# A change to a kernel

A Trainium2 kernel in raw Bass. Each change is traced through the code before it is run; then its result is given, and at the end why.

## The inputs

From the reference program:

~~~python
kernel_name = 'mk_seq_preln_d2_jaxref_r8_2521b6'
~~~

The reference program's inputs, by name, type and shape:

~~~text
L0_attn_x: float32 [2, 1024, 128]
L0_attn_w_qkv: float32 [384, 128]
L0_attn_w_proj: float32 [128, 128]
L0_attn_b_proj: float32 [128]
L0_attn_w_dwc: float32 [128, 3]
L0_attn_b_dwc: float32 [128]
L0_ffn_router_w: float32 [8, 128]
L0_ffn_w1: float32 [8, 128, 512]
L0_ffn_w2: float32 [8, 512, 128]
L1_attn_Wa: float32 [128, 128]
L1_attn_Wx: float32 [128, 128]
L1_attn_ba: float32 [128]
L1_attn_bx: float32 [128]
L1_attn_Lam: float32 [128]
L1_ffn_router_scale: float32 [128]
L1_ffn_router_w: float32 [128, 8]
L1_ffn_gating_w: float32 [8, 2, 256, 128]
L1_ffn_linear_w: float32 [8, 256, 128]
L1_ffn_per_expert_scale: float32 [8]
~~~

## The kernel

This version passes the check below. Parts that the changes do not touch are left out, as marked.

~~~python
import concourse.bass as bass
from concourse import mybir
from contextlib import ExitStack
BATCH, SEQ, CH = 2, 1024, 128
TOKENS = BATCH * SEQ
P = 128
TILES = TOKENS // P
TG = 4
GROUPS = TILES // TG
GT = TG * P
BT = TILES // BATCH
BG = GROUPS // BATCH
# ... lines 13 to 17 left out
EXPERTS, TOP = 8, 2
HID0, HID1 = 512, 256
SLOT_TILES = TOKENS * TOP // P + EXPERTS - 1
PEEL, STEPS = 3, 6
ROUNDS = (SLOT_TILES - PEEL - 1) // STEPS
# ... lines 23 to 25 left out
DUMP_TILES = SLOT_TILES - TOKENS * TOP // P + 1
# ... lines 27 to 29 left out
CHUNK = 1024
WCOLS = EXPERTS * (HID0 + HID0 + 2 * HID1 + HID1)
CHUNKS = WCOLS // CHUNK
LOW_POOL = 5
CHUNKS0 = EXPERTS * 2 * HID0 // CHUNK
# ... lines 35 to 37 left out
def two_layers(nc, x, wqkv, wproj, cols, rows, wpack, wa, wx, out, upto=99):
# ... lines 39 to 46 left out
    with ctx:
# ... lines 48 to 53 left out
        XNT = sb("XNT", [P, GROUPS, GT])
        BQ = sb("BQ", [P, 2, GROUPS, GT])
# ... lines 56 to 77 left out
        PAD = sb("PAD", [P, XW])
        IOTA8 = sb("IOTA8", [P, EXPERTS])
        EBASE = sb("EBASE", [P, EXPERTS])
        JIDX = sb("JIDX", [P, SLOT_TILES])
# ... lines 82 to 110 left out
        TE = sb("TE", [P, 2, SLOT_TILES * EXPERTS])
        TR = sb("TR", [P, 3, SLOT_TILES])
        TBL = sb("TBL", [P, 2, 2, SLOT_TILES], i32)
# ... lines 114 to 116 left out
        META = sb("META", [P, 2, SLOT_TILES, 2])
# ... lines 118 to 133 left out
        def part(c, low):
            at = (c if c < CHUNKS0 else c - CHUNKS0) * CHUNK
            if at < UP_COLS:
                at += low * UP_COLS
                return W[:, at:at + CHUNK]
            pairs = W[:, 2 * at:2 * (at + CHUNK)].rearrange("p (n two c) -> p n two c", two=2, c=CH)
            return pairs[:, :, low, :]
        def chunk(c):
            at = (c if c < CHUNKS0 else c - CHUNKS0) * CHUNK
# ... lines 143 to 145 left out
        names = """x0 x1 x2 x3 wqkv wproj small wawx const dest wraw0 wraw1 whi wlo dumped out
# ... lines 147 to 151 left out
        for n in """stats aggr ve rstd norm xs0 xs1 xs2 xt xh xl h1 gel h ht hh hl y ys yo0 yo1 yo2
# ... lines 153 to 161 left out
        def tile(c, i):
            return c if i is None else i * STEPS + c
        def column(c, i):
            return slice(c, c + 1) if i is None else bass.ds(i * STEPS + c, 1)
        def dma_count(c, i):
            return 16 * (c // 3 + 1) if i is None else (i * (STEPS // 3) + (c // 3 + 1)) * 16
        def pipeline(engine, step):
            for c in range(PEEL):
                step(c, None)
            with engine.Fori(0, ROUNDS) as i:
                for c in range(PEEL, PEEL + STEPS):
                    step(c, i)
            for c in range(LAST, SLOT_TILES):
                step(c, None)
        def sp_ffn(sp, l):
            B, RB = l * SLOT_TILES, l * 16 * (SLOT_TILES // 3)
            sp.wait_ge(s[f"padrow_{l}"], 1)
            for e in range(EXPERTS):
                r = sp.value_load(CNTI[0:1, l, 0, e:e + 1], min_val=e * REG, max_val=e * REG + TOKENS)
                sp.dma_start(slots_d[l][bass.ds(r, P), :], PAD[:, :]).then_inc(s[f"pads_{l}"], 16)
            sp.wait_ge(s[f"table_{l}"], 1)
            sp.wait_ge(s[f"scat_{l}"], 16 * TILES * TOP)
            sp.wait_ge(s[f"pads_{l}"], 16 * EXPERTS)
            def load(c, i):
                row = sp.value_load(TBL[0:1, l, 0, column(c, i)], min_val=0, max_val=XROWS - P)
                if c >= 3:
                    sp.wait_ge(s["meta"], tile(c, i) + (B - 2))
                sp.dma_start(XS[c % 3][:, :], slots_d[l][bass.ds(row, P), :]).then_inc(s[f"xs{c % 3}"], 16)
            pipeline(sp, load)
            for u in range(3):
                sp.wait_ge(s[f"yo{u}"], RB + 16 * (SLOT_TILES // 3))
            for g in range(GROUPS):
                for k in range(TOP):
                    r0 = k * TOKENS + g * GT
                    sp.dma_start(BQ[:, k, g].rearrange("p (t c) -> p t c", t=TG),
                                 ys_d[l][r0:r0 + GT, :].rearrange("(t p) c -> p t c", p=P)
                                 ).then_inc(s[f"yl{g}_{l}"], 16)
        @block.sync
        def _(sp):
            for g in range(GROUPS):
                sp.dma_start(X[:, g * TG:(g + 1) * TG, :], x_v[:, g * TG:(g + 1) * TG, :]
                             ).then_inc(s[f"x{g}"], 16)
                if g == 0:
                    sp.dma_start(WQKV[:, :], wqkv).then_inc(s["wqkv"], 16)
            def weights(first, end):
                for c in range(first, end):
                    if c >= 2:
                        sp.wait_ge(s["whi"], c - 1)
# ... lines 210 to 221 stand in the diff
            if upto >= 4:
                weights(CHUNKS0 + 2, CHUNKS)
            if upto >= 5:
                sp_ffn(sp, 1)
            if upto < 4:
                sp.wait_ge(s["wawx"], 32)
            done = {1: "x1a", 2: "x1a", 3: "res_0", 4: "xc"}.get(upto, "res_1")
            for g in range(GROUPS):
                sp.wait_ge(s[done], g + 1)
                sp.dma_start(out_v[:, g * TG:(g + 1) * TG, :], X[:, g * TG:(g + 1) * TG, :]
                             ).then_inc(s["out"], 16)
            sp.wait_ge(s["out"], 16 * GROUPS)
        def pool_rstd(pool, l, g):
            sl = slice(g * TG, (g + 1) * TG)
            pool.wait_ge(s["ve"], l * GROUPS + g + 1)
            nc.gpsimd.tensor_tensor(RSTD[:, l, sl], VE[:, l, sl], NEGHALF[:, :], ALU.pow
                                    ).then_inc(s["rstd"], 1)
        def pool_rms(pool, b):
            sl = slice(b * BT, (b + 1) * BT)
            pool.wait_ge(s["mse_1"], b + 1)
            nc.gpsimd.tensor_tensor(RSTD[:, 4, sl], VE[:, 4, sl],
                                    NEGHALF[:, 0:1].to_broadcast([P, BT]), ALU.pow).then_inc(s["rms_1"], 1)
        def pool_scatter(pool, l, b, tiles):
            pool.wait_ge(s[f"slot_{l}"], b + 1)
            pool.wait_ge(s[f"row_{l}"], b + 1)
            pool.wait_ge(s[f"copy_{l}"], b + 1)
            for t in range(b * BT + tiles.start, b * BT + tiles.stop):
                for k in range(TOP):
                    nc.gpsimd.indirect_dma_start(
                        slots_d[l][:, :], bass.IndirectOffsetOnAxis(SL[:, l, t, k:k + 1], 0),
                        PB[:, k, t, :], None, bounds_check=XROWS - 1, oob_is_err=False
                    ).then_inc(s[f"scat_{l}"], 16)
        def pool_ffn(pool, l):
            B, RB = l * SLOT_TILES, l * 16 * (SLOT_TILES // 3)
            def send(c, i):
                if c >= 3:
                    pool.wait_ge(s[f"yo{c % 3}"], dma_count(c - 3, i) + RB)
                pool.sem_inc(s["ysfree"], 1)
                pool.wait_ge(s["yrow"], tile(c, i) + (B + 1))
                pool.sem_inc(s["sent"], 1)
                nc.gpsimd.indirect_dma_start(
                    ys_d[l][:, :], bass.IndirectOffsetOnAxis(YROW[c % 3][:, :], 0),
                    YS[c % 3][:, :], None, bounds_check=TOP * TOKENS - 1, oob_is_err=False
                ).then_inc(s[f"yo{c % 3}"], 16)
            pipeline(pool, send)
        def pool_sum(pool, l, g):
            pool.wait_ge(s[f"yl{g}_{l}"], 16 * TOP)
            nc.gpsimd.tensor_tensor(Q[:, g], Q[:, g], K[:, g], ALU.add).then_inc(s[f"sum_{l}"], 1)
        @block.gpsimd
        def _(pool):
            g_ = nc.gpsimd
            c = [0]
            def const(ins, wait=True):
                c[0] += 1
                ins.then_inc(s["const"], 1)
                if wait:
                    pool.wait_ge(s["const"], c[0])
            const(g_.memset(NEGHALF[:, :], -0.5), False)
            const(g_.memset(ONES[:, :], 1.0), False)
            const(g_.memset(IDENT[:, :], 0.0), False)
            const(g_.memset(NLOWER[:, :], -1.0), False)
            const(g_.memset(RESET[:, :, :], 1.0), False)
            const(g_.memset(HEADM[:, :], 1.0), False)
            const(g_.memset(PAD[:, :], 0.0))
            const(g_.affine_select(out=IDENT[:, :], in_=IDENT[:, :], compare_op=ALU.not_equal, fill=1.0,
                                   base=0, pattern=[[-1, P]], channel_multiplier=1), False)
            const(g_.affine_select(out=NLOWER[:, :], in_=NLOWER[:, :], compare_op=ALU.is_ge, fill=0.0,
                                   base=0, pattern=[[-1, P]], channel_multiplier=1), False)
            const(g_.memset(RESET[:, :, 0:1], 0.0), False)
            hm = HEADM[:, :].rearrange("p (h d) -> p h d", d=HD)
            const(g_.affine_select(out=hm, in_=hm, compare_op=ALU.is_ge, fill=0.0,
                                   base=0, pattern=[[-HD, HEADS], [0, HD]], channel_multiplier=1))
            const(g_.affine_select(out=hm, in_=hm, compare_op=ALU.is_ge, fill=0.0,
                                   base=HD - 1, pattern=[[HD, HEADS], [0, HD]], channel_multiplier=-1), False)
            const(g_.memset(PAD[:, CH:CH + 1], float(NO_ROW)), False)
            for b in range(BATCH):
                const(g_.memset(O[:, b, 0:1], 0.0), False)
                const(g_.memset(O[:, b, SEQ + 1:SEQ + 2], 0.0), False)
            const(g_.memset(EPSC[:, :], FOCUS_EPS), False)
            const(g_.iota(IOTA8[:, :], pattern=[[1, EXPERTS]], base=0, channel_multiplier=0,
                          allow_small_or_imprecise_dtypes=True), False)
            const(g_.iota(EBASE[:, :], pattern=[[REG, EXPERTS]], base=0, channel_multiplier=0,
                          allow_small_or_imprecise_dtypes=True), False)
            const(g_.iota(JIDX[:, :], pattern=[[1, SLOT_TILES]], base=0, channel_multiplier=0,
                          allow_small_or_imprecise_dtypes=True))
            assert c[0] == NC_TOTAL, c[0]
            for g in range(GROUPS):
                pool_rstd(pool, 0, g)
            wl = [0]
            def low(n, end=LOW_POOL):
                for _ in range(n):
                    k = wl[0]
                    if k >= end:
                        return
                    wl[0] += 1
                    pool.wait_ge(s["whi"], k + 1)
                    g_.tensor_tensor(part(k, 1), chunk(k), part(k, 0).bitcast(f32), ALU.subtract
                                     ).then_inc(s["wlo"], 1)
            pool.wait_ge(s["bias"], 1)
            for g in range(GROUPS):
                pool.wait_ge(s["norm"], TG * (g + 1))
                g_.tensor_tensor(X[:, g * TG:(g + 1) * TG, :], X[:, g * TG:(g + 1) * TG, :],
                                 BIAS[:, 0:CH].unsqueeze(1).to_broadcast([P, TG, CH]), ALU.add
                                 ).then_inc(s["xb"], 1)
                low(1)
            if upto < 2:
                low(CHUNKS0)
            if upto >= 2:
                pool_rstd(pool, 1, 0)
                pool_rstd(pool, 1, 1)
                pool.wait_ge(s["o"], GROUPS)
                g_.iota(PB[:, :, :, CH:CH + 1].rearrange("p k t a -> p k (t a)"),
                        pattern=[[TOKENS, TOP], [P, TILES]], base=0, channel_multiplier=1,
                        allow_small_or_imprecise_dtypes=True).then_inc(s["dest"], 1)
                low(1)
                pool.wait_ge(s["dest"], 1)
                pool_scatter(pool, 0, 0, range(0, 2))
                pool_rstd(pool, 1, 2)
                pool_rstd(pool, 1, 3)
                pool_scatter(pool, 0, 0, range(2, BT))
                pool_scatter(pool, 0, 1, range(BT))
            if upto >= 3:
                pool_ffn(pool, 0)
                if upto == 3:
                    for g in range(GROUPS):
                        pool_sum(pool, 0, g)
            if upto >= 4:
                for b in range(BATCH):
                    for g in range(b * BG, (b + 1) * BG):
# ... lines 351 to 363 stand in the diff
                pool_scatter(pool, 1, 0, range(2, 3))
                pool_rms(pool, 1)
                pool_scatter(pool, 1, 0, range(3, BT))
                pool_scatter(pool, 1, 1, range(BT))
                pool_ffn(pool, 1)
                for g in range(GROUPS):
                    pool_sum(pool, 1, g)
        def act_copy(act, dst, src, sm):
            nc.scalar.activation(dst, src, ACT.Copy).then_inc(s[sm], 1)
        def act_turned(act, l, g):
            act.wait_ge(s[f"nT_ps_{l}"], g + 1)
            act_copy(act, XNT[:, g], turn_bank[l][g][:, :], f"nT_{l}")
        def act_second(act, l, b):
            sl = slice(b * BT, (b + 1) * BT)
            act.wait_ge(s["norm"], (2 * l + 1) * TILES + BT * (b + 1))
            act_copy(act, PB[:, 1, sl, 0:CH], PB[:, 0, sl, 0:CH], f"copy_{l}")
        def act_exps(act, l, b):
            sl = slice(b * BT, (b + 1) * BT)
            act.wait_ge(s[f"exps_{l}"], b + 1)
            nc.scalar.activation(EX[:, l, sl], EX[:, l, sl], ACT.Exp).then_inc(s[f"ex_{l}"], 1)
        def act_ffn(act, l):
            B, RB = l * SLOT_TILES, l * 16 * (SLOT_TILES // 3)
            F = HID0 if l == 0 else HID1
            def first(c, i):
                act.wait_ge(s["xt"], tile(c, i) + (B + 1))
                act_copy(act, XH[c % 3][:, :], bank[0][:, 0:P], "xh")
            def gelu(c, i):
                act.wait_ge(s["h1"], tile(c, i) + (B + 1))
                if l == 0:
                    nc.scalar.activation(H[c % 3][:, :], bank[1 + c % 3][:, :], ACT.Gelu).then_inc(s["gel"], 1)
                else:
                    nc.scalar.activation(G0[c % 3][:, :], bank[1 + c % 3][:, 0:F], ACT.Gelu_apprx_tanh
                                         ).then_inc(s["gel"], 1)
            def high(c, i):
                act.wait_ge(s["ht"], tile(c, i) + (B + 1))
                act_copy(act, HH[c % 3][:, 0:F], bank[4 + c % 2][:, 0:F], "hh")
            def weigh_low(c, i):
                act.wait_ge(s["y"], tile(c, i) + (B + 1))
                act.wait_ge(s["ysfree"], tile(c, i) + (B + 1))
                nc.scalar.activation(YS[c % 3][:, :], bank[6 + c % 2][:, CH:2 * CH], ACT.Copy,
                                     scale=META[:, l, column(c, i), 1]).then_inc(s["ylo"], 1)
            def step(c, i):
                if c + 1 < SLOT_TILES:
                    first(c + 1, i)
                if c >= 3:
                    weigh_low(c - 3, i)
                gelu(c, i)
                if c >= 1:
                    high(c - 1, i)
            first(0, None)
            pipeline(act, step)
            weigh_low(SLOT_TILES - 3, None)
            high(SLOT_TILES - 1, None)
            weigh_low(SLOT_TILES - 2, None)
            weigh_low(SLOT_TILES - 1, None)
        @block.scalar
        def _(act):
# ... lines 421 to 427 left out
            def high(n, end=CHUNKS0):
                for _ in range(n):
                    k = wh[0]
                    if k >= end:
                        return
                    wh[0] += 1
                    act.wait_ge(s[f"wraw{k % 2}"], 16 * (k // 2 + 1))
                    act_copy(act, part(k, 0), chunk(k), "whi")
            act.wait_ge(s["bias_ps"], 1)
            act_copy(act, BIAS[:, :], bank[7][:, 0:CH + EXPERTS], "bias")
            def turned(g):
                act.wait_ge(s["xnT_ps"], g + 1)
                act_copy(act, XNT[:, g], bank[g % 2][:, :], "xnT")
            def squares(g):
                act.wait_ge(s["k"], g + 1)
                a_.activation(K[:, g], bank[2][:, :], ACT.Relu).then_inc(s["rk"], 1)
                act.wait_ge(s["rk"], g + 1)
                if g >= 2:
                    act.wait_ge(s["k3"], g - 1)
                a_.activation(SQ[:, 1, g % 2], K[:, g], ACT.Square, bias=EPSC[:, :]).then_inc(s["k2"], 1)
                act.wait_ge(s["q"], g + 1)
                a_.activation(Q[:, g], bank[4][:, :], ACT.Relu).then_inc(s["rq"], 1)
                act.wait_ge(s["rq"], g + 1)
                if g >= 2:
                    act.wait_ge(s["q3"], g - 1)
                a_.activation(SQ[:, 0, g % 2], Q[:, g], ACT.Square, bias=EPSC[:, :]).then_inc(s["q2"], 1)
            def attention_out(g):
                act.wait_ge(s["oT_ps"], g + 1)
                act_copy(act, O[:, g // 2, 1 + (g % 2) * GT:1 + (g % 2 + 1) * GT], v_bank[g][:, :],
                         "o")
            turned(0)
            for g in range(GROUPS):
                if g + 1 < GROUPS:
                    turned(g + 1)
                squares(g)
                if g < 2:
                    high(1)
            high(1)
            attention_out(0)
            attention_out(1)
            high(1)
            attention_out(2)
            high(1)
            attention_out(3)
            if upto < 2:
                high(CHUNKS0)
            if upto >= 2:
                act_turned(act, 0, 0)
# ... lines 476 to 481 stand in the diff
                act_exps(act, 0, 1)
                high(CHUNKS0)
                a_.activation(WARM[:, 0:1], EPSC[:, :], ACT.Gelu)
            if upto >= 3:
                act_ffn(act, 0)
            if upto >= 4:
                act.wait_ge(s["y"], SLOT_TILES)
# ... lines 489 to 497 stand in the diff
                                  bias=COLS[:, C_BA:C_BA + 1]).then_inc(s["r"], 1)
                    act.wait_ge(s["i_ps"], g + 1)
                    a_.activation(K[:, g], bank[4 + g % 2][:, :], ACT.Sigmoid,
                                  bias=COLS[:, C_BX:C_BX + 1]).then_inc(s["i"], 1)
                def decay(groups):
# ... lines 503 to 526 stand in the diff
                act_exps(act, 1, 1)
                high(CHUNKS, CHUNKS)
                a_.activation(WARM[:, 1:2], EPSC[:, :], ACT.Gelu_apprx_tanh)
                act_ffn(act, 1)
        def transposes(pe, dst, src, g, ln, sm_out):
            for t in range(TG):
                if ln is not None:
                    pe.wait_ge(s["norm"], ln * TILES + g * TG + t + 1)
                last = nc.tensor.transpose(dst[:, t * P:(t + 1) * P], src(t), IDENT[:, :])
            last.then_inc(s[sm_out], 1)
        def pe_turn(pe, l, g):
            if l == 1 and g >= 2:
                pe.wait_ge(s["nT_1"], g - 1)
            transposes(pe, turn_bank[l][g], lambda t: PB[:, 0, g * TG + t, 0:CH], g, 2 * l + 1, f"nT_ps_{l}")
        def pe_logits(pe, l, b):
            if l == 1:
                pe.wait_ge(s["rsc"], 1)
            rw = COLS[:, C_R0:C_R0 + EXPERTS] if l == 0 else RSC[:, :]
            for g in range(b * BG, (b + 1) * BG):
                pe.wait_ge(s[f"nT_{l}"], g + 1)
                for t in range(TG):
                    at = ((g % BG) * TG + t) * EXPERTS
                    last = nc.tensor.matmul(logit_bank[l][b][:, at:at + EXPERTS], XNT[:, g, t * P:(t + 1) * P],
                                            rw, start=True, stop=True)
            last.then_inc(s[f"logit_ps_{l}"], 1)
        def pe_rank(pe, l, b):
            pe.wait_ge(s[f"sel_{l}"], b + 1)
            o = rank_bank[l][b][:, 0:BT * EXPERTS].rearrange("p (t e) -> p t e", e=EXPERTS)
            nc.tensor.matmul(o, NLOWER[:, :], M[:, l, b].rearrange("p e t -> p t e"), start=True, stop=False)
            last = nc.tensor.matmul(o, ONES[:, :], MC[:, l, b].rearrange("p e t -> p t e"), start=False, stop=(b == 0))
            if b == 1:
                before = MC[:, l, 0, :, BT - 1]
                nc.tensor.matmul(o, ONES[:, :], before.unsqueeze(1).to_broadcast([P, BT, EXPERTS]),
                                 start=False, stop=True)
                n = rank_bank[l][b][:, BT * EXPERTS:(BT + 1) * EXPERTS]
                nc.tensor.matmul(n, ONES[:, :], before, start=True, stop=False)
                last = nc.tensor.matmul(n, ONES[:, :], MC[:, l, 1, :, BT - 1], start=False, stop=True)
            last.then_inc(s[f"rank_ps_{l}"], 1)
        def pe_ffn(pe, l):
            B, RB = l * SLOT_TILES, l * 16 * (SLOT_TILES // 3)
            F = HID0 if l == 0 else HID1
            up_h, up_l = (W[:, i * UP_COLS:(i + 1) * UP_COLS].rearrange("p (e n) -> p e n", e=EXPERTS)
                          for i in range(2))
            dn = W[:, 2 * UP_COLS:2 * UP_COLS + 2 * EXPERTS * F].rearrange("p (e k n) -> p e k n", e=EXPERTS, n=2 * CH)
            held = [pe.alloc_register(f"expert{u}_{l}") for u in range(3)]
            def fetch(c, i):
                pe.reg_load(held[c % 3], TBL[0:1, l, 1, column(c, i)])
            def expert(c):
# ... lines 575 to 596 left out
            def down(c, i):
                e = expert(c)
                pe.wait_ge(s["hl"], tile(c, i) + (B + 1))
                if c >= 2:
                    pe.wait_ge(s["ys"], tile(c, i) + (B - 1))
# ... lines 602 to 611 left out
            def step(c, i):
                if c + 1 < SLOT_TILES:
                    xpose(c + 1, i)
                else:
                    pe.wait_ge(s["xl"], B + SLOT_TILES)
# ... lines 617 to 621 left out
                if c + 1 < SLOT_TILES:
# ... lines 623 to 627 left out
            hxpose(SLOT_TILES - 1, None)
            down(SLOT_TILES - 2, None)
            down(SLOT_TILES - 1, None)
        @block.tensor
        def _(pe):
            mm = nc.tensor.matmul
            pe.wait_ge(s["const"], NC_TOTAL)
# ... lines 635 to 674 left out
            def attend(g):
                pe.wait_ge(s["kvb"], 2 * (g // 2 + 1))
                pe.wait_ge(s["q3"], g + 1)
                pe.wait_ge(s["rk"], GROUPS)
                pe.wait_ge(s["rq"], GROUPS)
                pe.wait_ge(s["xnT"], GROUPS)
# ... lines 681 to 687 left out
            def turn_out(g):
                pe.wait_ge(s["ot"], g + 1)
                pe.wait_ge(s["vr"], GROUPS - 1 + g % 2)
# ... lines 691 to 693 left out
            def output(g):
                pe.wait_ge(s["o"], 2 * (g // 2) + 2)
                pe.wait_ge(s["wk"], 3)
                pe.wait_ge(s["xnT"], GROUPS)
                if g >= 2:
                    pe.wait_ge(s["x1a"], g - 1)
                    if upto >= 2:
                        pe.wait_ge(s["nT_0"], g - 1)
                b, first = g // 2, (g % 2) * GT
                for t in range(TG):
                    for k in range(3):
                        at = first + t * P + k
                        last = mm(bank[g % 2][:, t * P:(t + 1) * P], O[:, b, at:at + P], WK[:, k, :],
                                  start=(k == 0), stop=(k == 2))
                last.then_inc(s["proj"], 1)
            turn(0)
            turn(1)
            project(0)
            turn(2)
            project(1)
            kv_sum(0)
            turn(3)
            project(2)
            kv_sum(1)
            project(3)
            attend(0)
            attend(1)
            kv_sum(2)
            turn_out(0)
            turn_out(1)
            kv_sum(3)
            output(0)
            output(1)
            attend(2)
            attend(3)
            turn_out(2)
            turn_out(3)
            if upto >= 2:
                pe_turn(pe, 0, 0)
                pe_turn(pe, 0, 1)
                pe_logits(pe, 0, 0)
            output(2)
            if upto >= 2:
                pe_rank(pe, 0, 0)
            output(3)
            if upto >= 2:
                pe_turn(pe, 0, 2)
                pe_turn(pe, 0, 3)
                pe_logits(pe, 0, 1)
                pe_rank(pe, 0, 1)
            if upto >= 3:
# ... lines 745 to 762 stand in the diff
                        pe.wait_ge(s["xc"], g - 1)
# ... lines 764 to 779 stand in the diff
                pe_rank(pe, 1, 1)
                pe_ffn(pe, 1)
        def ln_stats(v, l, g, src):
            for t in range(g * TG, (g + 1) * TG):
                nc.vector.bn_stats(ST[:, l, t], src(t)).then_inc(s["stats"], 1)
            for t in range(g * TG, (g + 1) * TG):
                v.wait_ge(s["stats"], l * TILES + t + 1)
                nc.vector.bn_aggr(MV[:, l, t], ST[:, l, t]).then_inc(s["aggr"], 1)
            v.wait_ge(s["aggr"], l * TILES + TG * (g + 1))
            sl = slice(g * TG, (g + 1) * TG)
            nc.vector.tensor_scalar_add(VE[:, l, sl], MV[:, l, sl, 1], LN_EPS).then_inc(s["ve"], 1)
        def ln_norm(v, l, g, src, dst):
            v.wait_ge(s["rstd"], l * GROUPS + g + 1)
            for t in range(g * TG, (g + 1) * TG):
                nc.vector.tensor_scalar(dst(t), src(t), MV[:, l, t, 0:1], RSTD[:, l, t:t + 1],
                                        ALU.subtract, ALU.mult).then_inc(s["norm"], 1)
        def dve_mse(v, b):
            sl = slice(b * BT, (b + 1) * BT)
            v.wait_ge(s["rstd"], 3 * GROUPS + BG * (b + 1))
            ve = VE[:, 4, sl]
            nc.vector.tensor_tensor(ve, MV[:, 3, sl, 1], RSTD[:, 3, sl], ALU.mult).then_inc(s["msq"], 1)
            v.wait_ge(s["msq"], 2 * b + 1)
            nc.vector.tensor_tensor(ve, ve, RSTD[:, 3, sl], ALU.mult).then_inc(s["msq"], 1)
            v.wait_ge(s["msq"], 2 * b + 2)
            nc.vector.tensor_scalar_add(ve, ve, RMS_EPS).then_inc(s["mse_1"], 1)
        def dve_route(v, l, b, chain):
            V = nc.vector
            sl = slice(b * BT, (b + 1) * BT)
            def link(ins):
                chain[0] += 1
                ins.then_inc(s[f"chain_{l}"], 1)
                v.wait_ge(s[f"chain_{l}"], chain[0])
            def plain(ins):
                chain[0] += 1
                ins.then_inc(s[f"chain_{l}"], 1)
            logit = logit_bank[l][b][:, 0:BT * EXPERTS].rearrange("p (t e) -> p t e", e=EXPERTS)
            v.wait_ge(s[f"logit_ps_{l}"], b + 1)
            V.tensor_copy(LG[:, l, sl], logit).then_inc(s[f"lg_{l}"], 1)
            v.wait_ge(s[f"lg_{l}"], b + 1)
            for t in range(b * BT, (b + 1) * BT):
                plain(V.max(V8[:, l, t], LG[:, l, t]))
            v.wait_ge(s[f"chain_{l}"], chain[0])
            for t in range(b * BT, (b + 1) * BT):
                plain(V.max_index(I8[:, l, t], V8[:, l, t], LG[:, l, t]))
            v.wait_ge(s[f"chain_{l}"], chain[0])
            link(V.tensor_copy(IF[:, l, sl], I8[:, l, sl, 0:TOP]))
            full = [P, BT, TOP, EXPERTS]
            link(V.tensor_tensor(OH[:, l, sl], IOTA8[:, :].unsqueeze(1).unsqueeze(1).to_broadcast(full),
# ... lines 828 to 890 left out
        def dve_table(v, l, chain):
# ... lines 892 to 903 left out
            full = [P, SLOT_TILES, EXPERTS]
# ... lines 905 to 915 left out
        def dve_ffn(v, l):
            B, RB = l * SLOT_TILES, l * 16 * (SLOT_TILES // 3)
# ... lines 918 to 925 left out
            def weigh(c, i):
                v.wait_ge(s["ylo"], tile(c, i) + (B + 1))
                V.scalar_tensor_tensor(YS[c % 3][:, :], bank[6 + c % 2][:, 0:CH], META[:, l, column(c, i), 1],
                                       YS[c % 3][:, :], ALU.mult, ALU.add).then_inc(s["ys"], 1)
# ... lines 930 to 938 left out
            def step(c, i):
                if c + 1 < SLOT_TILES:
# ... lines 941 to 949 left out
            weigh(SLOT_TILES - 3, None)
            hlow(SLOT_TILES - 1, None)
            weigh(SLOT_TILES - 2, None)
            weigh(SLOT_TILES - 1, None)
# ... lines 954 to 959 left out
        def _(v):
# ... lines 961 to 963 left out
            v.wait_ge(s["const"], NC_TOTAL)
# ... lines 965 to 1018 left out
            norm(1)
            v.wait_ge(s["wproj"], 16)
            V.tensor_scalar_mul(WK[:, 0], WP[:, :], COLS[:, 0:1]).then_inc(s["wk"], 1)
            V.tensor_scalar_mul(WK[:, 2], WP[:, :], COLS[:, 2:3]).then_inc(s["wk"], 1)
            V.scalar_tensor_tensor(WK[:, 1], WP[:, :], COLS[:, 1:2], WP[:, :], ALU.mult, ALU.add
                                   ).then_inc(s["wk"], 1)
            norm(2)
            features(0)
            stats(3)
            norm(3)
            features(1)
            features(2)
            kv_block(0)
            attended(0)
            attended(1)
            features(3)
            kv_block(1)
            projected(0)
            projected(1)
            pbrow = lambda t: PB[:, 0, t, 0:CH]
            def stats_in(l, g, done, n):
                v.wait_ge(s[done], n)
                ln_stats(v, l, g, xrow)
            def low(first, end):
                for k in range(first, end):
                    v.wait_ge(s["whi"], k + 1)
                    v.wait_ge(s["wlo"], k)
                    V.tensor_tensor(part(k, 1), chunk(k), part(k, 0).bitcast(f32), ALU.subtract
                                    ).then_inc(s["wlo"], 1)
            if upto < 2:
                attended(2)
                attended(3)
                projected(2)
                projected(3)
            if upto >= 2:
                chain = [0]
                stats_in(1, 0, "x1a", 1)
                stats_in(1, 1, "x1a", 2)
                attended(2)
                attended(3)
                ln_norm(v, 1, 0, xrow, pbrow)
                ln_norm(v, 1, 1, xrow, pbrow)
                dve_route(v, 0, 0, chain)
                dve_weights(v, 0, 0, chain)
                dve_slots(v, 0, 0, chain)
                projected(2)
                projected(3)
                stats_in(1, 2, "x1a", 3)
# ... lines 1067 to 1077 stand in the diff
                    for g in range(GROUPS):
                        dve_residual(v, 0, g)
            if upto >= 4:
                v.wait_ge(s["y"], SLOT_TILES)
                low(CHUNKS0, CHUNKS0 + 2)
                def norm3(g):
                    ln_norm(v, 2, g, xrow, lambda t: XN[:, t, :])
                for b in range(BATCH):
                    for g in range(b * BG, (b + 1) * BG):
                        dve_residual(v, 0, g)
                        stats_in(2, g, "res_0", g + 1)
                    for g in range(b * BG, (b + 1) * BG):
                        norm3(g)
                def carried(g):
                    v.wait_ge(s["alam"], 1)
                    v.wait_ge(s["e"], g + 1)
                    V.tensor_scalar_mul(Q[:, g], Q[:, g], ALAM[:, :]).then_inc(s["at"], 1)
                    v.wait_ge(s["at"], g + 1)
                    at = Q[:, g].rearrange("p (t c) -> p t c", t=TG)
                    V.tensor_tensor(XN[:, g * TG:(g + 1) * TG], at, at, ALU.mult).then_inc(s["t2"], 1)
                def recurrence(g):
                    v.wait_ge(s["sq"], g + 1)
                    v.wait_ge(s["ix"], g + 1)
                    V.tensor_tensor(K[:, g], K[:, g], XN[:, g * TG:(g + 1) * TG].rearrange("p t c -> p (t c)"),
                                    ALU.mult).then_inc(s["bt"], 1)
                    v.wait_ge(s["bt"], g + 1)
                    v.wait_ge(s["at"], g + 1)
                    if g:
                        v.wait_ge(s["yscan"], g)
                    b, first = g // 2, 1 + (g % 2) * GT
                    V.tensor_tensor_scan(O[:, b, first:first + GT], Q[:, g], K[:, g],
                                         0.0 if g % 2 == 0 else O[:, b, first - 1:first],
                                         ALU.mult, ALU.add).then_inc(s["yscan"], 1)
                def added(g):
                    v.wait_ge(s["yT"], g + 1)
                    V.tensor_tensor(X[:, g * TG:(g + 1) * TG, :],
                                    bank[6 + g % 2][:, :].rearrange("p (t c) -> p t c", t=TG),
                                    X[:, g * TG:(g + 1) * TG, :], ALU.add).then_inc(s["xc"], 1)
                carried(0)
                carried(1)
                recurrence(0)
                recurrence(1)
            if upto == 4:
                carried(2)
                carried(3)
                for g in (2, 3):
                    recurrence(g)
                for g in range(GROUPS):
                    added(g)
                low(CHUNKS0 + 2, CHUNKS)
            if upto >= 5:
                chain = [0]
                added(0)
                stats_in(3, 0, "xc", 1)
                added(1)
                stats_in(3, 1, "xc", 2)
                ln_norm(v, 3, 0, xrow, pbrow)
                ln_norm(v, 3, 1, xrow, pbrow)
# ... lines 1136 to 1146 stand in the diff
                stats_in(3, 3, "xc", 4)
                ln_norm(v, 3, 2, xrow, pbrow)
                ln_norm(v, 3, 3, xrow, pbrow)
                dve_mse(v, 1)
                dve_route(v, 1, 1, chain)
                dve_weights(v, 1, 1, chain)
                dve_slots(v, 1, 1, chain)
                dve_table(v, 1, chain)
                low(CHUNKS0 + 2, CHUNKS)
                dve_ffn(v, 1)
                for g in range(GROUPS):
                    dve_residual(v, 1, g)
NC_TOTAL = 21
_INS = ["x", "wqkv", "wproj", "cols", "rows", "wpack", "wa", "wx"]
def layout(i):
    import numpy as np
    c = np.ascontiguousarray
    cols = np.concatenate([
        i["L0_attn_w_dwc"], i["L0_attn_b_dwc"][:, None], i["L1_attn_ba"][:, None], i["L1_attn_bx"][:, None],
        i["L1_attn_Lam"][:, None], i["L1_ffn_router_scale"][:, None], i["L0_ffn_router_w"].T,
        i["L1_ffn_router_w"]], axis=1)
    rows = np.concatenate([i["L0_attn_b_proj"], i["L1_ffn_per_expert_scale"]])[None, :]
    w1 = i["L0_ffn_w1"].transpose(1, 0, 2).reshape(P, -1)
    w2 = i["L0_ffn_w2"].reshape(EXPERTS, HID0 // P, P, CH).transpose(2, 0, 1, 3).reshape(P, -1)
    gate = i["L1_ffn_gating_w"].transpose(3, 0, 1, 2).reshape(P, -1)
    lin = i["L1_ffn_linear_w"].reshape(EXPERTS, HID1 // P, P, CH).transpose(2, 0, 1, 3).reshape(P, -1)
    return {"x": c(i["L0_attn_x"]), "wqkv": c(i["L0_attn_w_qkv"].T), "wproj": c(i["L0_attn_w_proj"].T),
            "cols": c(cols), "rows": c(rows), "wpack": c(np.concatenate([w1, w2, gate, lin], axis=1)),
            "wa": c(i["L1_attn_Wa"]), "wx": c(i["L1_attn_Wx"])}
def kernel(**inputs):
    import numpy as _np
    import concourse.bacc as _bacc
    from concourse import mybir as _mybir
    from concourse.bass_utils import run_bass_kernel_spmd as _run
    nc = _bacc.Bacc("TRN2", target_bir_lowering=False, num_devices=1)
    laid = layout({k: _np.asarray(v) for k, v in inputs.items()})
    args = [nc.dram_tensor(f"in_{n}", laid[n].shape, _mybir.dt.from_np(laid[n].dtype), kind="ExternalInput").ap()
            for n in _INS]
    out = nc.dram_tensor("out_0", (BATCH, SEQ, CH), _mybir.dt.float32, kind="ExternalOutput").ap()
    two_layers(nc, *args, out, upto=UPTO)
    r = _run(nc, [{f"in_{n}": laid[n] for n in _INS}], core_ids=[0])
    return r.results[0]["out_0"]
UPTO = 5
~~~

## The check

Each version is built for the chip and then run in the instruction-level simulator with its race detector on. The run must end, and the outputs must be finite and agree with the reference within bounds. A version can fail by a data race, a semaphore race, a deadlock, NaN or inf, wrong values, a read of memory that it has not written, or a refusal by the build. The simulator fills memory that was never written with NaN and refuses most reads of bytes that still belong to an earlier tile. The race detector takes semaphore waits and drains, with what follows from them, as order. Queue order serves between TensorE's matmuls and transposes, except in the row-tile case below; on another engine it does not order a compute instruction's write after an earlier compute instruction's read, whatever the distance. It also counts as data races, when nothing orders them, two engines on one PSUM bank and 32-partition quadrant, reads included; two matmuls from different row tiles of one tiling mode into one bank and quadrant; and two Pool instructions in which different Q7 cores both read or both write the same 16 partitions, the cores being counted from each operand's start partition. A wait on an engine's compute instruction covers its earlier compute instructions. Most reads of SBUF or PSUM bytes last written under another tensor's name are refused, padding included.

## Change 1, to the kernel above

~~~diff
--- before.py
+++ after.py
@@ -210,12 +210,13 @@
                         sp.wait_ge(s["wlo"], c - 1)
                     sp.dma_start(RAW[:, c % 2, :], wpack[:, c * CHUNK:(c + 1) * CHUNK]
                                  ).then_inc(s[f"wraw{c % 2}"], 16)
-            weights(0, CHUNKS0 + 2 if upto >= 4 else CHUNKS0)
+            weights(0, 2)
             sp.wait_ge(s["const"], 11)
             for l in range(2):
                 for d in range(DUMP_TILES):
                     sp.dma_start(slots_d[l][DUMP + d * P:DUMP + (d + 1) * P, :], PAD[:, :]
                                  ).then_inc(s["dumped"], 16)
+            weights(2, CHUNKS0 + 2 if upto >= 4 else CHUNKS0)
             sp.wait_ge(s["dumped"], 16 * 2 * DUMP_TILES)
             if upto >= 3:
                 sp_ffn(sp, 0)
@@ -351,13 +352,20 @@
                         pool_sum(pool, 0, g)
                     for g in range(b * BG, (b + 1) * BG):
                         pool_rstd(pool, 2, g)
-                for g in range(GROUPS):
+                def gated_in(g):
                     pool.wait_ge(s["i"], g + 1)
                     g_.tensor_tensor(K[:, g], K[:, g], XNT[:, g], ALU.mult).then_inc(s["ix"], 1)
+                gated_in(0)
+                gated_in(1)
+            if upto == 4:
+                gated_in(2)
+                gated_in(3)
             if upto >= 5:
                 pool_rstd(pool, 3, 0)
                 pool_rstd(pool, 3, 1)
                 pool_rms(pool, 0)
+                gated_in(2)
+                gated_in(3)
                 pool_scatter(pool, 1, 0, range(0, 2))
                 pool_rstd(pool, 3, 2)
                 pool_rstd(pool, 3, 3)
@@ -476,6 +484,7 @@
                 act_turned(act, 0, 1)
                 act_second(act, 0, 0)
                 act_exps(act, 0, 0)
+                high(2)
                 act_turned(act, 0, 2)
                 act_turned(act, 0, 3)
                 act_second(act, 0, 1)
@@ -489,9 +498,10 @@
                 high(2, CHUNKS)
                 act.wait_ge(s["small"], 32)
                 a_.activation(ALAM[:, :], COLS[:, C_LAM:C_LAM + 1], ACT.Sigmoid).then_inc(s["alam"], 1)
-                def gates(g):
+                def turned_in(g):
                     act.wait_ge(s["t3_ps"], g + 1)
                     act_copy(act, XNT[:, g], bank[g % 2][:, :], "t3")
+                def gates(g):
                     act.wait_ge(s["res_0"], g + 1)
                     act.wait_ge(s["r_ps"], g + 1)
                     a_.activation(Q[:, g], bank[2 + g % 2][:, :], ACT.Sigmoid,
@@ -503,24 +513,32 @@
                     for g in groups:
                         act.wait_ge(s["r"], g + 1)
                         a_.activation(Q[:, g], Q[:, g], ACT.Exp, scale=-float(np.log(8.0))).then_inc(s["e"], 1)
+                def scale_in(groups):
                     for g in groups:
                         act.wait_ge(s["t2"], g + 1)
                         a_.activation(XN[:, g * TG:(g + 1) * TG], XN[:, g * TG:(g + 1) * TG],
                                       ACT.Sqrt, scale=-1.0, bias=ONES[:, 0:1]).then_inc(s["sq"], 1)
+                turned_in(0)
+                turned_in(1)
                 gates(0)
                 gates(1)
                 decay((0, 1))
+                scale_in((0, 1))
+                turned_in(2)
+                turned_in(3)
                 gates(2)
                 gates(3)
                 decay((2, 3))
-                high(2, CHUNKS)
             if upto == 4:
+                scale_in((2, 3))
                 high(CHUNKS, CHUNKS)
             if upto >= 5:
                 act_turned(act, 1, 0)
                 act_turned(act, 1, 1)
                 act_second(act, 1, 0)
                 act_exps(act, 1, 0)
+                scale_in((2, 3))
+                high(2, CHUNKS)
                 act_turned(act, 1, 2)
                 act_turned(act, 1, 3)
                 act_second(act, 1, 1)
@@ -745,18 +763,16 @@
                 pe_ffn(pe, 0)
             if upto >= 4:
                 pe.wait_ge(s["wawx"], 32)
-                for g in range(GROUPS):
+                def turned_in(g):
                     if g >= 2:
                         pe.wait_ge(s["t3"], g - 1)
                     transposes(pe, bank[g % 2], lambda t: XN[:, g * TG + t, :], g, 2, "t3_ps")
+                def gate_products(g):
                     pe.wait_ge(s["t3"], g + 1)
                     if g >= 2:
                         pe.wait_ge(s["i"], g - 1)
                     mm(bank[2 + g % 2][:, :], WA[:, :], XNT[:, g], start=True, stop=True).then_inc(s["r_ps"], 1)
                     mm(bank[4 + g % 2][:, :], WX[:, :], XNT[:, g], start=True, stop=True).then_inc(s["i_ps"], 1)
-                pe.wait_ge(s["ys"], SLOT_TILES)
-                pe.wait_ge(s["r"], GROUPS)
-                pe.wait_ge(s["i"], GROUPS)
                 def scanned(g):
                     pe.wait_ge(s["yscan"], g + 1)
                     if g >= 2:
@@ -764,16 +780,27 @@
                     b, first = g // 2, 1 + (g % 2) * GT
                     transposes(pe, bank[6 + g % 2], lambda t: O[:, b, first + t * P:first + (t + 1) * P], g,
                                None, "yT")
+                turned_in(0)
+                turned_in(1)
+                gate_products(0)
+                gate_products(1)
+                turned_in(2)
+                turned_in(3)
+                pe.wait_ge(s["ys"], SLOT_TILES)
                 scanned(0)
                 scanned(1)
+                gate_products(2)
+                gate_products(3)
+                pe.wait_ge(s["r"], GROUPS)
+                pe.wait_ge(s["i"], GROUPS)
                 if upto >= 5:
                     pe_turn(pe, 1, 0)
                     pe_turn(pe, 1, 1)
                     pe_logits(pe, 1, 0)
+                    pe_rank(pe, 1, 0)
                 scanned(2)
                 scanned(3)
             if upto >= 5:
-                pe_rank(pe, 1, 0)
                 pe_turn(pe, 1, 2)
                 pe_turn(pe, 1, 3)
                 pe_logits(pe, 1, 1)
@@ -1067,11 +1094,12 @@
                 stats_in(1, 3, "x1a", 4)
                 ln_norm(v, 1, 2, xrow, pbrow)
                 ln_norm(v, 1, 3, xrow, pbrow)
+                low(LOW_POOL, LOW_POOL + 2)
                 dve_route(v, 0, 1, chain)
                 dve_weights(v, 0, 1, chain)
                 dve_slots(v, 0, 1, chain)
                 dve_table(v, 0, chain)
-                low(LOW_POOL, CHUNKS0)
+                low(LOW_POOL + 2, CHUNKS0)
             if upto >= 3:
                 dve_ffn(v, 0)
                 if upto == 3:
@@ -1136,11 +1164,11 @@
                 dve_mse(v, 0)
                 carried(2)
                 carried(3)
-                recurrence(2)
-                recurrence(3)
                 dve_route(v, 1, 0, chain)
                 dve_weights(v, 1, 0, chain)
                 dve_slots(v, 1, 0, chain)
+                recurrence(2)
+                recurrence(3)
                 added(2)
                 stats_in(3, 2, "xc", 3)
                 added(3)
~~~

### Trace

1. The diff, in its order.
 - SP: `weights(0, 2)` comes first. Then follow the wait `const >= 11`, the dump DMAs out of `PAD` into `slots_d`, and `weights(2, ...)`. It touches RAW, PAD, `wraw*`, `const`, `dumped`, `whi`, `wlo`.
 - Pool: the `ix` loop becomes `gated_in(g)`. Groups 0 and 1 stay early; groups 2 and 3 follow `pool_rms(pool, 0)`. It touches K, XNT, `i`, `ix`.
 - Act layer 0: `high(2)` is added after `act_exps(act, 0, 0)`. It touches RAW, W, `whi`.
 - Act layer 1: `turned_in`, `gates`, `decay` and `scale_in` are split, and `high(2, CHUNKS)` moves later. It touches XNT, Q, K, XN, banks 0 to 5, `t3`, `r`, `i`, `e`, `sq`.
 - PE: the loop is split into `turned_in` and `gate_products`, mixed with `scanned`; `pe_rank(pe, 1, 0)` moves ahead of `scanned(2)`. It touches banks 0 to 7.
 - DVE layer 0: `low(LOW_POOL, LOW_POOL + 2)` goes before the second route, and the later call starts at 7.
 - DVE layer 1: `recurrence(2)` and `recurrence(3)` go after route, weights and slots of batch 0.

2. SP hunk, what the old order provided. CHUNKS0 = 8*2*512/1024 = 8. Before the change, `weights(0, CHUNKS0 + 2)` ran c = 0..9 ahead of the dumps, and every c >= 2 waited `sp.wait_ge(s["whi"], c - 1)`. The first `whi` comes from Act's `high`, issued after `act.wait_ge(s["bias_ps"], 1)`. The printed PE block begins with `pe.wait_ge(s["const"], NC_TOTAL)`, and `bias_ps` is the completion of a PE product. So the old dumps followed all 21 constants, whatever number stood in the wait on `const`.

3. SP hunk, what the new order provides. The X, `wqkv` and RAW DMAs are only issued. For c = 0 and 1 the test `if c >= 2` is false, so no `whi` or `wlo` wait is met. The only wait SP meets before the first dump is `sp.wait_ge(s["const"], 11)`. Question: does a count of 11 cover every write to PAD?

4. Counting `const` on Pool: NEGHALF 1, ONES 2, IDENT 3, NLOWER 4, RESET 5, HEADM 6, PAD zero 7 (waited). Then IDENT select 8, NLOWER select 9, RESET column 10, first `hm` select 11 (waited), second `hm` select 12, `const(g_.memset(PAD[:, CH:CH+1], float(NO_ROW)), False)` 13. Next come four O columns 14 to 17, EPSC 18, three iotas 19 to 21. The total 21 equals NC_TOTAL, so the count is right. The full clear of PAD is number 7 and is covered by 11. The NO_ROW column is number 13 and is not.

5. Overlap. The dump reads `PAD[:, :]`, all XW columns of all 128 partitions. PAD has shape [P, XW], and the memset addresses column CH of it, so the read includes bytes that number 13 writes. At `const = 11` Pool is released as well: its own wait after number 11 is for 11. Pool then issues the second `hm` select and the PAD memset while SP issues the dump DMAs. Does anything hold the memset back until the DMA has read? Pool's printed code waits on nothing between 11 and 13, and it does not wait for `dumped` there. Does anything hold the DMA back until 13? SP waits only for 11. Neither order exists.

6. Could the queue supply the order? The DMA runs on the SDMA engines and the memset on Pool. The Trainium skill's DMA page says the ordering an author has is a completion semaphore; engines are independent and synchronise only through semaphores. Here none connects the two accesses. The later `sp.wait_ge(s["dumped"], ...)` orders only SP's later work. The read of column CH by the first dumps and the Pool write to it form a data race on every schedule, because it follows from the missing edge and not from timing. Its side effect, dump rows holding 0 or NO_ROW, is secondary.

7. RAW slots under the new order: chunks 0 and 1 fill slots 0 and 1, and chunk 2 waits `whi >= 1` and `wlo >= 1`. The waits are the same as before, since the split at 2 only inserts the dumps. This closes.

8. Act `high(2)` in layer 0. Five were done earlier (two in the loop and three single calls), so k = 5 and 6. Chunk 5 needs `whi`, `wlo` >= 4 and chunk 6 needs 5. Pool's fifth `low(1)` follows `pool.wait_ge(s["o"], GROUPS)`, and all four `o` copies precede this point on Act. No cycle is seen. DVE's `low(5, 7)` waits `whi` 6, 7 and `wlo` 5, 6, all supplied by then; the later call starts at 7. Closed.

9. Layer 1 for deadlock. Act `scale_in((0, 1))` waits `t2` 1 and 2 from DVE `carried(0)` and `carried(1)`, which need `e` 1 and 2 from the preceding `decay((0, 1))`. PE `scanned(0)` needs `yscan` 1, so `sq` 1 and `ix` 1; Pool's `gated_in(0)` needs only `i` 1. Then `gate_products(2)` needs `t3` 3, which Act issues after `scale_in((0, 1))`. DVE `carried(2)` needs `e` 3, from Act after `gates(2)`, which needs `r_ps` 3. All can advance.

10. Pool `gated_in(2)` follows `pool_rms(pool, 0)`, released by `dve_mse(v, 0)`, which precedes `carried(2)`. DVE's slots need the rank product, and `pe_rank(pe, 1, 0)` now stands before `scanned(2)`, so `recurrence(2)` after slots makes no cycle with it. Act's `scale_in((2, 3))` needs `t2` 3 and 4, issued by DVE ahead of route. No cycle.

11. PSUM reuse: `turned_in(2)` into bank 0 waits `t3 >= 1`; `gate_products(2)` into banks 2 and 4 waits `i >= 1`, and Act issues `r` before `i`. These close. The bank assignments in `rank_bank`, `turn_bank` and `logit_bank` are left out, so the moved `pe_rank` cannot be settled; it is not needed for the finding.

12. Weighing. The reordered compute shows no deadlock. The dump DMA reading `PAD[:, :]` against Pool's thirteenth constant, the NO_ROW memset, stands unordered and is met at the start of the run, ahead of any later effect. The forecast is a data race on PAD column CH.

Verdict before the run: it fails with a data race (chance of passing: 4 in 100).

### Result

The version failed with a data race.

~~~text
RaceCondition: Single-core race (core 0)
READ(PAD) without proper synchronization with prior op WRITE(PAD) which is Pool instruction #18, but this READ is only synchronized with Pool instructions through #16. The current op is SDMA packets on HWDGE queue of SP (qSPDynamicHW) engines 0,1,2,3,4,5,6,7,8,9,10,11,12,13,14,15 (#7 on engine 0).
Prior Instruction I-944 :  PL Memset out=[dt.float32@PAD_set+128:[[130, 128], [1, 1]]] mode=Const constant=1233125376  update:S[s_const]++1
Current Instruction I-60 :  SP DMACopy wait:S[s_const]>=11 out=[dt.float32@slots0_set+2263040:[[130, 128], [1, 130]]] in=[dt.float32@PAD_set:[[130, 128], [1, 130]]] queue=qSPDynamicHW mode=Copy oob_is_err=True cce_op=AluOpType.bypass single_packet=False ant_dge_precooked=True  update:S[s_dumped]+=16
~~~

## Trying a fix

Steps 4 and 5 already found this fault: SP's DMACopy waits `s_const` for 11 and reads 130 columns of PAD, while Pool instruction #18 is the memset at `PAD_set+128`, constant 13. The message's #16 is constant 11. Waiting for `NC_TOTAL` leaves no uncounted increment.

~~~diff
--- before.py
+++ after.py
@@ -212,5 +212,5 @@
                                  ).then_inc(s[f"wraw{c % 2}"], 16)
             weights(0, 2)
-            sp.wait_ge(s["const"], 11)
+            sp.wait_ge(s["const"], NC_TOTAL)
             for l in range(2):
                 for d in range(DUMP_TILES):
~~~

All 21 constants, the PAD column included, then complete before the first dump. Pool needs nothing from SP to finish them, so no deadlock comes with the wait, and chunks 0 and 1 still load first. The remaining risk is a second fault in the moved layer 1 work that this early race hid, above all a PSUM bank of the moved `pe_rank` whose assignment is left out; the printed waits appear to close the rest. Chance of passing: 85 in 100.

The patched version passed the check.

The pass confirms that waiting for `NC_TOTAL` cures the race in the simulator; the patched version was not run on a chip. The wait counts eight constants past the `NO_ROW` column, so the dumps give up their overlap with numbers 14 to 21; chunks 0 and 1 are still issued ahead of it. Moving the column's memset up, after the full clear of `PAD` and Pool's wait for it (number 7) and early enough to be among the first 11 constants, would be another way; it was not run. The other moves were tested only together, with nothing failing.

## Why change 1 failed

A wait on a count orders a reader after the writes that it counts and what is ordered before them. The last write to the bytes read has to be among these, or be ordered before the reader in another way. Which writes a count of 11 covers follows from the order of the `const(...)` calls; the Trainium skill's page "Trainium Architecture — The Big Picture" adds that engines synchronise only through semaphores. Before the change the `whi` waits of the third and later chunks likely protected these lines; the product behind `bias_ps` is left out. On a chip, dump rows could carry 0 in place of `NO_ROW`; how often, and what that does to the output, is not run.

The trace in hindsight. The cause was reached. Steps 3 to 5 decided it, and recounted they hold, as do the five earlier `high` chunks, the `low(5, 7)` waits and the total of 21. Step 2 rests in part on the left-out PE product that raises `bias_ps`, and step 10 on left-out slot lines; step 11 leaves the bank tables open. The result settles the `PAD` race. The pass of the patched version, which differs only in that wait, settles for the simulator the doubts over the layer 1 reordering and the moved `pe_rank(pe, 1, 0)`.

To carry over. When a transfer is moved ahead of a block of waits, recount its own remaining wait against every write to the buffer it reads, including a later partial rewrite such as one column, because the waits it left behind may have been what ordered it.
